# A change to a kernel

A Trainium2 kernel in raw Bass. Each change is traced through the code before it is run; then its result is given, and at the end why.

## The inputs

From the reference program:

~~~python
kernel_name = 'mk_adj_preln_d4_adj_r2_3fbf34'
~~~

The reference program's inputs, by name, type and shape:

~~~text
x: float32 [8, 1024, 64]
adj: int32 [8, 1024, 1024]
L0_gnn_W_q: float32 [64, 64]
L0_gnn_W_k: float32 [64, 64]
L0_gnn_W_v: float32 [64, 64]
L1_gnn_Wv: float32 [4, 64, 64]
L1_gnn_bv: float32 [4, 64]
L1_gnn_Wq: float32 [4, 64, 64]
L1_gnn_bq: float32 [4, 64]
L1_gnn_Wk: float32 [4, 64, 64]
L1_gnn_bk: float32 [4, 64]
L2_gnn_lin_w: float32 [64, 64]
L2_gnn_lin_b: float32 [64]
L2_gnn_W_w: float32 [64, 128]
L2_gnn_a: float32 [64, 1]
L3_gnn_W: float32 [64, 64]
L3_gnn_a: float32 [128]
L3_gnn_W_res: float32 [64, 64]
L3_gnn_gamma: float32 [64]
L3_gnn_beta: float32 [64]
~~~

## The kernel

This version passes the check below. Parts that the changes do not touch are left out, as marked.

~~~python
from contextlib import ExitStack
import concourse.bass as bass
from concourse import mybir
F32 = mybir.dt.float32
I32 = mybir.dt.int32
F16 = mybir.dt.float16
BF16 = mybir.dt.bfloat16
U8 = mybir.dt.uint8
ALU = mybir.AluOpType
ACT = mybir.ActivationFunctionType
AX = mybir.AxisListType
P = 128
BANK = 512
LN_EPS = 1e-05
MASKED = -float(2 ** 90)
SLOPE = 0.2
# ... lines 17 to 19 left out
STARTS = 1
MASK_SLOTS = 4
def wait(eng, sem, value):
    if not isinstance(value, int) or value > 0:
        eng.wait_ge(sem, value)
def hold_waits(eng, sems):
    eng.sem_inc(sems["passed"], 1)
class Shared:
    def __init__(self, nc, ctx, B, N, D):
        def sb(name, shape, dt):
            return ctx.enter_context(nc.sbuf_tensor(name, shape, dt))
        def ps(name, shape, dt):
            return ctx.enter_context(nc.psum_tensor(name, shape, dt))
        self.nc, self.B, self.N, self.D, self.NB = nc, B, N, D, N // P
        NB = self.NB
# ... lines 35 to 37 left out
        self.probs_t = sb("probs_t", [P, NB, P], F32)
        self.y = sb("y", [P, 2, NB, D], F32)
        self.centred = sb("centred", [P, NB, D], F32)
        self.square = sb("square", [P, NB, D], F32)
# ... lines 42 to 57 stand in the diff
    def block(self, b, i):
        return self.x[:, bass.ds(b, 1), i, :].rearrange("p a d -> p (a d)")
# ... lines 60 to 63 left out
def wait_for_bank(pe, s, sems, b, K, k, needs):
    if isinstance(b, int) and b == 0:
        wait(pe, sems["fill_copied"], max(k - 3, needs))
    else:
        wait(pe, sems["fill_copied"], b * K + k)
# ... lines 69 to 95 left out
def layer_norm_apply(g, s, sems, b, par, done, y_free):
# ... lines 97 to 100 left out
    s.nc.gpsimd.tensor_tensor(s.y[:, par, :, :], s.centred[:],
                              s.stat[:, 7, :].unsqueeze(2).to_broadcast([P, s.NB, s.D]),
                              ALU.mult).then_inc(sems["y_ready"], 1)
def turn_y(pe, s, par, half, bank):
    for i in range(s.NB // 2):
        last = s.nc.tensor.matmul(bank[0:s.D, i * P:(i + 1) * P], s.y[:, par, half * s.NB // 2 + i, :], s.ident[:],
                                  start=True, stop=True, skip_group_check=True)
    return last
def turn_probs(pe, s, sems, probs, u):
    pe.wait_ge(sems["probs_ready"], u + 1)
    wait(pe, sems["half0_copied"], STARTS + u)
    wait(pe, sems["half1_copied"], STARTS + u)
# ... lines 113 to 142 stand in the diff
    hold_waits(v, sems)
    s.nc.vector.tensor_tensor_reduce(out=out, in0=logits, in1=mask, scale=1.0, scalar=-3e38, op0=ALU.add,
                                     op1=ALU.max, accum_out=s.rowmax[:, slot:slot + 1])
    v.drain()
    s.nc.vector.tensor_scalar(s.negmax[:, slot:slot + 1], s.rowmax[:, slot:slot + 1], bias_scale, None,
                              ALU.mult).then_inc(sems["logits_ready"], 1)
# ... lines 149 to 160 stand in the diff
    for name in NORM_SEMS if normed else []:
        sp.sem_inc(sems[name], 2)
    for name in STARTED:
        if name in sems:
            sp.sem_inc(sems[name], STARTS)
def make_sems(nc, ctx, layer, more=()):
    return {n: ctx.enter_context(nc.semaphore(f"{layer}_{n}")) for n in UNIT_SEMS + list(more)}
def dot_layer(nc, s, layer, heads, w_dram, b_dram, adj_dram=None, x_dram=None):
    B, N, D, NB, H = s.B, s.N, s.D, s.NB, heads
    U = NB * H
    leaky = H > 1
    QK = 2 * H
    PIECES = 2
    WIDTH = s.N // PIECES
    K = 2 + PIECES * QK + H
    LOADS = 2
    AHEAD = 3
    with ExitStack() as ctx:
        def sb(name, shape, dt):
            return ctx.enter_context(nc.sbuf_tensor(f"{layer}_{name}", shape, dt))
        sems = make_sems(nc, ctx, layer, ["mask_kept0", "mask_kept1", "mask_kept2", "mask_kept3", "x_in0", "x_in1", "x_in", "relu_ready", "masked_ready", "bound_ready", "zeros_ready"]
                         + [f"adj_in{i}" for i in range(LOADS)])
        wqk = sb("wqk", [P, QK, 2, D], F32)
        wv = sb("wv", [P, H, D], F32)
        wabs = sb("wabs", [P, QK, D], F32)
        ones = sb("ones", [P, P], F32)
        bound = sb("bound", [P, 12], F32)
# ... lines 188 to 194 stand in the diff
        masked = sb("masked", [P, 2, N], F32) if leaky else None
        acc = sb("acc", [P, D], F32)
# ... lines 197 to 203 stand in the diff
        def fills_before(n):
            return min(K, n if leaky else n + n // 5)
# ... lines 206 to 208 left out
        def _(sp):
            start_sems(sp, sems, normed=adj_dram is None)
# ... lines 211 to 232 left out
                    sp.wait_ge(sems["mask_ready"], m + 1)
# ... lines 234 to 257 left out
                wait(g, sems["logits_ready"], STARTS + MASK_SLOTS * four + i + 1 - MASK_SLOTS)
                hold_waits(g, sems)
                nc.gpsimd.tensor_scalar(s.mask[:, i, :], adj32[:, i % LOADS, :], -MASKED, MASKED, ALU.mult, ALU.add
                                        ).then_inc(sems["mask_ready"], 1)
# ... lines 262 to 265 left out
                wait(g, sems["logits_ready"], STARTS + u - 1)
                nc.gpsimd.tensor_tensor(masked[:, n % 2, :], relu4[:, n % 2, :], s.mask[:, i, :], ALU.add
                                        ).then_inc(sems["masked_ready"], 1)
            def graph(b, par, last_graph):
                for n in range(U):
                    if n == 1:
                        layer_norm_centre(g, s, sems, next_norm(s, b), b + 2)
                    if n == 6:
                        layer_norm_apply(g, s, sems, next_norm(s, b), par, b + 2, b * K + 2)
                    if leaky and not (last_graph and n + 3 >= U):
                        i = ((n + 3) // H) % NB
                        mask_relu((b + (n + 3) // U) * (NB // 2) + i // 2, i % 2, n + 3, b * U + n + 3)
                    if not leaky and not (last_graph and n + AHEAD >= NB):
                        mask(b * (NB // MASK_SLOTS) + (n + AHEAD) // MASK_SLOTS, (n + AHEAD) % MASK_SLOTS)
# ... lines 280 to 296 left out
        def _(pe):
            def fill(b, par, k):
                bank = fill_bank(s, b, k)
                wait_for_bank(pe, s, sems, b, K, k, 0 if k < 2 else 2)
                if k < 2:
                    pe.wait_ge(sems["y_ready"], b + 1)
                    last = turn_y(pe, s, par, k, bank)
                elif k < 2 + PIECES * QK:
                    p, piece = divmod(k - 2, PIECES)
                    last = nc.tensor.matmul(bank[:, 0:WIDTH], wqk[:, p, :, :].rearrange("p a d -> p (a d)"),
                                            s.hT[:, piece * WIDTH:(piece + 1) * WIDTH], start=True, stop=True)
                else:
                    v = k - 2 - PIECES * QK
                    each = NB // H
                    for i in range(each):
                        j = v * each + i
                        last = nc.tensor.matmul(bank[:, i * H * D:(i + 1) * H * D], s.hT[:, j * P:(j + 1) * P],
                                                wv[:].rearrange("p h d -> p (h d)"), start=True, stop=True,
                                                skip_group_check=True)
                last.then_inc(sems["fill_ready"], 1)
            def score(b, par, n, u):
                i, h = n // H, n % H
                wait(pe, sems["logits_ready"], STARTS + u - 1)
                if n < 3:
                    pe.wait_ge(sems["fill_copied"], b * K + 2 + PIECES * QK)
# ... lines 322 to 327 left out
                last.then_inc(sems["scores_ready"], 1)
            def graph(b, par, project, last_graph):
# ... lines 330 to 337 stand in the diff
                        score(b + 1, 1 - par, n + 3 - U, u + 3)
# ... lines 339 to 354 stand in the diff
                fill(0, 0, k)
            wait(pe, sems["fill_copied"], K)
# ... lines 357 to 378 left out
            def graph(b, par, project, last_graph):
                for n in range(U):
                    u = b * U + n
                    copy_half(a, nc.scalar.copy, s, sems, 1, u)
                    if not (last_graph and n + 1 == U):
                        exponentials(a, s, sems, logits[:, (n + 1) % 2, :], probs[:, (n + 1) % 2, :],
                                     (n + 1) % 4, u + 1, exp_scale)
                    fills = steps_fills(n, project)
                    for k in fills[:1]:
                        high_part(b + 1, 1 - par, k)
                    if leaky and not (last_graph and n + 3 >= U):
                        relu(n + 3, u + 3)
                    for k in fills[1:]:
                        high_part(b + 1, 1 - par, k)
# ... lines 393 to 406 left out
        def _(v):
            def take_fill(b, par, k):
# ... lines 409 to 412 left out
                elif k < 2 + PIECES * QK:
# ... lines 414 to 420 left out
                    else:
                        last = nc.vector.tensor_tensor(kl[:, par, h, cols], bank[:, 0:WIDTH], kh[:, par, h, cols], ALU.subtract)
                else:
# ... lines 424 to 430 stand in the diff
                if leaky:
                    v.wait_ge(sems["masked_ready"], u + 1)
                    masked_max(v, s, sems, scores[n % 2], n % 4, neg_scale, logits[:, n % 2, :], masked[:, n % 2, :])
                else:
                    v.wait_ge(sems["scores_ready"], u + 1)
                    v.wait_ge(sems["mask_ready"], u + 1)
                    masked_max(v, s, sems, scores[n % 2], n % 4, neg_scale, logits[:, n % 2, :],
                               s.mask[:, n % MASK_SLOTS, :])
# ... lines 439 to 457 stand in the diff
                    nc.vector.scalar_tensor_tensor(out=leaked[:], in0=acc[:], scalar=SLOPE, in1=acc[:], op0=ALU.mult, op1=ALU.max)
                    v.drain()
                    nc.vector.scalar_tensor_tensor(out=xb, in0=leaked[:], scalar=1.0 / H, in1=xb, op0=ALU.mult, op1=ALU.add)
# ... lines 461 to 469 stand in the diff
                    if n == 0:
# ... lines 471 to 480 stand in the diff
                v.wait_ge(sems["x_in0"], 16)
                layer_norm_mean(v, s, sems, 0, 0)
# ... lines 483 to 491 left out
            nc.vector.scalar_tensor_tensor(out=wabs[:], in0=wqk[:, :, 0, :], scalar=-1.0, in1=wqk[:, :, 0, :],
                                           op0=ALU.mult, op1=ALU.max).then_inc(sems["weights_ready"], 1)
            if adj_dram is not None:
# ... lines 495 to 501 stand in the diff
            nc.vector.tensor_scalar(bound[:, 0:2].bitcast(I32), bound[:, 2:4].bitcast(I32), EXP_BITS, None, ALU.bitwise_and)
            v.drain()
# ... lines 504 to 536 left out
def additive_layer(nc, s, lin_w, lin_b, W_w, a_w):
    B, N, D, NB = s.B, s.N, s.D, s.NB
    K = 9
# ... lines 540 to 545 left out
    with ExitStack() as ctx:
        def sb(name, shape, dt):
            return ctx.enter_context(nc.sbuf_tensor(f"l2_{name}", shape, dt))
        sems = make_sems(nc, ctx, "l2", ["vector_sets", "scalar_sets", "vector_summed", "scalar_summed", "coded", "elu_parts", "elu_exp",
                                         "raw_turned", "x_added"])
# ... lines 551 to 555 left out
        ones = sb("ones", [P, P], F32)
# ... lines 557 to 562 left out
        signs = sb("signs", [P, WIN], F32)
        signs_code = sb("signs_code", [P, 2, WIN], BF16)
# ... lines 565 to 576 stand in the diff
        flat = [t[:].rearrange("p j d -> p (j d)") for t in (low, high)]
# ... lines 578 to 582 left out
        def scalar_count(u, k):
            b, n = divmod(u, NB)
# ... lines 585 to 592 stand in the diff
        def fills_of(n, project):
            return (FILLS[n], 3) if project and n in FILLS else (0, 0)
# ... lines 595 to 603 left out
                wait(sp, sems["logits_ready"], STARTS + u - 1)
                load_mask(sp, s, sems, u, u % 2)
        @block.gpsimd
        def _(g):
            def elu_add(b):
                g.wait_ge(sems["elu_exp"], b + 1)
                nc.gpsimd.tensor_tensor(high[:], high[:], low[:], ALU.add).then_inc(sems["x_added"], 1)
                g.wait_ge(sems["x_added"], STARTS + 2 * b + 1)
                nc.gpsimd.tensor_tensor(s.graph(b), s.graph(b), high[:], ALU.add).then_inc(sems["x_added"], 1)
            for b in range(B):
                layer_norm_centre(g, s, sems, next_norm(s, b), b + 2)
                layer_norm_apply(g, s, sems, next_norm(s, b), b % 2, b + 2, b * K + 2)
# ... lines 616 to 625 stand in the diff
                    last = turn_y(pe, s, par, k, bank)
                elif k < 4:
                    last = nc.tensor.matmul(bank[0:D, :], lwT[:], s.hT[:, both[k - 2]], start=True, stop=True)
                elif k < 8:
                    lhs = (w2 if k < 6 else w1)[:].rearrange("p a d -> p (a d)")
                    last = nc.tensor.matmul(bank[:], lhs, hpT[:, both[k % 2]], start=True, stop=True)
                else:
                    for j in range(NB):
                        last = nc.tensor.matmul(bank[:, j * D:(j + 1) * D], s.hT[:, j * P:(j + 1) * P], lwT[:],
                                                start=True, stop=True, skip_group_check=True)
                last.then_inc(sems["fill_ready"], 1)
            def sum_set(par, n, u, buf, k):
# ... lines 638 to 648 left out
                else:
                    at = vector_count(u, k)
                    pe.wait_ge(sems["vector_sets"], at + 1)
                    for half in range(2):
                        for part in range(2):
                            for g in range(G):
                                last = nc.tensor.matmul(s.scores[g * ROWS:(g + 1) * ROWS, buf, half, :], signs_code[:, par, window],
# ... lines 656 to 662 stand in the diff
                for half in range(2):
                    for part in range(2):
                        nc.tensor.matmul(s.scores[:, buf, half, :], quarter[:, par, :],
                                         parts(w_code[:, par, half * BANK:(half + 1) * BANK])[:, :, part],
# ... lines 667 to 704 stand in the diff
                at = scalar_count(u, k)
                wait(a, sems["scalar_summed"], at + 1 - SCALAR_RING)
                for g in range(G):
                    column = n * PAIRS + g * SETS + k
                    last = nc.scalar.activation(scalar_ring[:, at % SCALAR_RING, g, :], w[:, par, :], ACT.Relu,
                                                bias=r[:, par, column:column + 1])
                last.then_inc(sems["scalar_sets"], 1)
            def run(b, par, n, u, buf, before=True):
                slot = 1 - buf
                a.wait_ge(sems["fill_copied"], (b + 1) * K)
                for k in range(SETS):
                    if k in ON_SCALAR[n]:
                        make_set(par, n, u, k)
                    if not before:
                        continue
                    if k == EXP:
# ... lines 721 to 727 stand in the diff
                    run(b, b % 2, n, b * NB + n, n % 2, before=(b > 0 or n > 0))
            exponentials(a, s, sems, logits[:], logits[:], 1, B * NB - 1, 1.0, buffers=1)
            copy_half(a, nc.scalar.copy, s, sems, 1, B * NB - 1)
            elu_exp(a, s, sems, low, B - 1)
        @block.vector
        def _(v):
            def take_fill(b, par, k):
                bank = fill_bank(s, b, k)
                v.wait_ge(sems["fill_ready"], b * K + k + 1)
                half = slice((k % 2) * BANK, (k % 2 + 1) * BANK)
# ... lines 738 to 743 left out
                elif k < 8:
                    pairs = slice((k % 2) * BANK // 2, (k % 2 + 1) * BANK // 2)
                    for odd in range(2):
                        rows = slice(odd * D, (odd + 1) * D)
                        last = nc.vector.tensor_scalar(r[rows, par, pairs],
# ... lines 749 to 755 stand in the diff
            def find_range(par):
# ... lines 757 to 797 left out
            def run(b, par, n, u, buf, fills, before=True, encode=False):
                first, count = fills
                for k in range(SETS):
# ... lines 801 to 812 left out
                    if encode and n == 5 and k == 7:
                        find_range(1 - par)
                        wait(v, sems["x_added"], STARTS + 2 * b)
                    if encode and (n, k) in ((5, 11), (6, 11)):
                        code_half_w(1 - par, n - 5)
                    if encode and n == 7 and k == 4:
# ... lines 819 to 836 stand in the diff
                elu_parts(v, s, sems, z[:], low, high)
            def logit(buf, u):
                v.wait_ge(sems["scalar_summed"], scalar_count(u, SETS))
                v.wait_ge(sems["vector_summed"], vector_count(u, SETS))
                v.wait_ge(sems[f"mask_in{buf}"], 16 * (u // 2) + 16)
# ... lines 842 to 851 stand in the diff
            def graph(b, par):
# ... lines 853 to 858 stand in the diff
            nc.vector.memset(hpT[D:P, :], 0.0)
            nc.vector.memset(ones[:], 1.0)
# ... lines 861 to 864 left out
            nc.vector.tensor_scalar(acol[:, 1:2], acol[:, 0:1], 0.0, 2.0, ALU.is_ge, ALU.mult).then_inc(sems["weights_ready"], 1)
# ... lines 866 to 892 left out
            code_signs(0)
# ... lines 894 to 903 stand in the diff
    B, N, D, NB = s.B, s.N, s.D, s.NB
    K = 9
    with ExitStack() as ctx:
        def sb(name, shape, dt):
            return ctx.enter_context(nc.sbuf_tensor(f"l3_{name}", shape, dt))
        sems = make_sems(nc, ctx, "l3", ["relu_ready", "base_ready", "elu_parts", "elu_exp", "elu_ready", "out_mean", "out_centred",
                                         "out_square", "out_seed", "out_scaled", "x_done", "stored"])
# ... lines 911 to 915 left out
        ones = sb("ones", [P, P], F32)
        a_dst = sb("a_dst", [P, P], F32)
        whT = sb("whT", [P, N], F32)
# ... lines 919 to 925 stand in the diff
        logits = sb("logits", [P, 2, N], F32)
        probs = sb("probs", [P, 2, N], F32)
        z = sb("z", [P, 2, NB, D], F32)
        low = sb("low", [P, NB, D], F32)
# ... lines 930 to 936 stand in the diff
        @block.sync
        def _(sp):
            start_sems(sp, sems, normed=True)
            sp.wait_ge(sems["weights_ready"], 1)
            for to, at in ((w[0:D, :], w_dram), (wres[0:D, :], w_res),
# ... lines 942 to 944 left out
                sp.dma_start(to, at).then_inc(sems["weights_in"], 16)
            def store(b):
                sp.wait_ge(sems["x_done"], STARTS + b + 1)
# ... lines 948 to 969 left out
                g.wait_ge(sems["fill_copied"], b * K + 6)
                wait(g, sems["logits_ready"], STARTS + u - 1)
# ... lines 972 to 986 left out
            def graph(b, par, project, norm, first=False):
                for n in range(NB):
                    if n + 3 < NB:
                        mask(b, par, n + 3)
                    elif project:
                        mask(b + 1, 1 - par, n + 3 - NB)
                    if n == 1 and not first:
                        out_centre(b - 1)
                    if n == 2 and norm:
                        layer_norm_centre(g, s, sems, next_norm(s, b), b + 2)
                    if n == 4 and not first:
                        out_scale(b - 1)
                    if n == 6 and norm:
                        layer_norm_apply(g, s, sems, next_norm(s, b), par, b + 2, b * K + 2)
# ... lines 1001 to 1012 left out
        def _(pe):
            def fill(b, par, k):
# ... lines 1015 to 1024 left out
                else:
                    for j in range(NB):
                        nodes = slice(j * P, (j + 1) * P)
                        if k == 6:
                            out_, lhs, rhs = bank[:, j:j + 1], whT[:, nodes], acol[:, 0:1]
                        else:
# ... lines 1031 to 1059 stand in the diff
                if k in (4, 5):
                    a.wait_ge(sems["fill_ready"], b * K + k + 1)
                    nc.scalar.activation(dst[:, par, (k % 2) * BANK:(k % 2 + 1) * BANK], fill_bank(s, b, k), ACT.Copy,
                                         scale=1.0 - SLOPE).then_inc(sems["high_ready"], 1)
            def take_relu(b, par, n):
                a.wait_ge(sems["fill_copied"], b * K + 7)
                wait(a, sems["logits_ready"], STARTS + b * NB + n - 1)
                nc.scalar.activation(relu[:, n % 2, :], dst[:, par, :], ACT.Relu, bias=src[:, par, n:n + 1]
                                     ).then_inc(sems["relu_ready"], 1)
            def graph(b, par, project, first=False):
                for n in range(NB):
                    u = b * NB + n
                    copy_half(a, nc.scalar.copy, s, sems, 0, u)
                    copy_half(a, nc.scalar.copy, s, sems, 1, u)
                    if n + 1 < NB or project:
                        exponentials(a, s, sems, logits[:, (n + 1) % 2, :], probs[:, (n + 1) % 2, :], (n + 1) % 4, u + 1, 1.0)
                    if project:
                        for k in range(fills_before(n), fills_before(n + 1)):
                            dst_fill(b + 1, 1 - par, k)
                    if n + 3 < NB:
                        take_relu(b, par, n + 3)
                    elif project:
                        take_relu(b + 1, 1 - par, n + 3 - NB)
                    if n == 0 and not first:
                        elu_exp(a, s, sems, low, b - 1)
# ... lines 1085 to 1099 left out
        def _(v):
            def take_fill(b, par, k):
                bank = fill_bank(s, b, k)
                cols = slice((k % 2) * BANK, (k % 2 + 1) * BANK)
                if k in (4, 5):
                    v.wait_ge(sems["high_ready"], b * 2 + k - 4 + 1)
                    last = nc.vector.tensor_scalar(dst_slope[:, par, cols], bank[:], SLOPE, None, ALU.mult)
                else:
                    v.wait_ge(sems["fill_ready"], b * K + k + 1)
                    if k < 2:
                        last = nc.vector.tensor_scalar(s.hT[0:D, cols], bank[0:D, :], 0.0, None, ALU.max)
                    elif k < 4:
                        last = nc.vector.tensor_copy(whT[0:D, cols], bank[0:D, :])
                    elif k == 6:
# ... lines 1114 to 1120 stand in the diff
                v.wait_ge(sems["relu_ready"], u + 1)
                wait(v, sems["probs_ready"], u - 1)
# ... lines 1123 to 1131 stand in the diff
            def out_mean(b):
                wait(v, sems["x_done"], STARTS + b)
# ... lines 1134 to 1138 left out
                nc.vector.tensor_scalar(total[:, 1, :], total[:, 0, :], 1.0 / D, None, ALU.mult).then_inc(sems["out_mean"], 1)
# ... lines 1140 to 1152 left out
                nc.vector.tensor_tensor(s.graph(b), s.graph(b), total_, ALU.add).then_inc(sems["x_done"], 1)
            def elu(b, par):
                v.drain()
                wait(v, sems["x_done"], STARTS + b)
                elu_parts(v, s, sems, z[:, par, :, :], low, high)
            def graph(b, par, project, norm, first=False):
                for n in range(NB):
                    u = b * NB + n
                    fills = list(range(fills_before(n), fills_before(n + 1))) if project else []
                    if n > 0:
                        finish(par, n - 1, u - 1)
                    elif not first:
# ... lines 1165 to 1174 stand in the diff
                    if n == 1 and not first:
# ... lines 1176 to 1179 left out
                        out_seed(b - 1)
                    if n == 6 and not first:
# ... lines 1182 to 1187 stand in the diff
            nc.vector.memset(ones[:], 1.0)
            nc.vector.memset(whT[D:P, :], 0.0).then_inc(sems["weights_ready"], 1)
            v.wait_ge(sems["weights_in"], 16 * 6)
            v.drain()
            nc.vector.tensor_scalar(a_dst[:], ones[:], acol[:, 1:2], None, ALU.mult).then_inc(sems["weights_ready"], 1)
# ... lines 1193 to 1209 left out
def gnn_stack(nc, x, adj, L0_gnn_W_q, L0_gnn_W_k, L0_gnn_W_v, L1_gnn_Wv, L1_gnn_bv, L1_gnn_Wq, L1_gnn_bq,
              L1_gnn_Wk, L1_gnn_bk, L2_gnn_lin_w, L2_gnn_lin_b, L2_gnn_W_w, L2_gnn_a, L3_gnn_W, L3_gnn_a,
              L3_gnn_W_res, L3_gnn_gamma, L3_gnn_beta, out):
    B, N, D = x.shape
    H = L1_gnn_Wq.shape[0]
# ... lines 1215 to 1223 left out
def constants(nc, s):
    with nc.semaphore("zeroed") as zeroed, nc.semaphore("ones_ready") as ones_ready, nc.Block() as block:
        @block.vector
# ... lines 1227 to 1239 stand in the diff
def kernel(**inputs):
    import numpy as np
# ... lines 1242 to 1251 left out
~~~

## The check

Each version is built for the chip and then run in the instruction-level simulator with its race detector on. The run must end, and the outputs must be finite and agree with the reference within bounds. A version can fail by a data race, a semaphore race, a deadlock, NaN or inf, wrong values, a read of memory that it has not written, or a refusal by the build. The simulator fills memory that was never written with NaN and refuses most reads of bytes that still belong to an earlier tile.

## Change 1, to the kernel above

~~~diff
--- before.py
+++ after.py
@@ -42,16 +42,13 @@
         self.hT = sb("hT", [P, N], F32)
         self.stat = sb("stat", [P, 8, NB], F32)
         self.minus_half = sb("minus_half", [P, NB], F32)
-        self.turned_out = sb("turned_out", [P, P], F32)
         self.ident = sb("ident", [P, P], F32)
-        self.add_halves = sb("add_halves", [P, D], F32)
         self.rowmax = sb("rowmax", [P, 4], F32)
         self.negmax = sb("negmax", [P, 4], F32)
-        self.rowsum = sb("rowsum", [P, 4], F32)
         self.rinv = sb("rinv", [P, 4], F32)
         self.scores = ps("scores", [P, 2, 2, BANK], F32)
         self.turned = ps("turned", [P, NB, P], F32)
-        self.outT = ps("outT", [P, BANK], F32)
+        self.out = ps("unit_out", [P, BANK], F32)
         self.fill = ps("fill", [P, BANK], F32)
     def graph(self, b):
         return self.x[:, bass.ds(b, 1), :, :].rearrange("p a t d -> p (a t) d")
@@ -113,30 +110,19 @@
     for j in range(s.NB):
         last = s.nc.tensor.transpose(s.turned[:, j, :], probs[:, j * P:(j + 1) * P], s.ident[:])
     last.then_inc(sems["turned_ready"], 1)
-def probs_times_values(pe, s, sems, values, u):
+def probs_times_values(pe, s, sems, values, u, out, buffers=1):
     pe.wait_ge(sems["half0_copied"], STARTS + u + 1)
     pe.wait_ge(sems["half1_copied"], STARTS + u + 1)
-    wait(pe, sems["out_copied"], STARTS + u)
+    wait(pe, sems["unit_done"], STARTS + u + 1 - buffers)
     for j in range(s.NB):
-        half = j % 2
-        last = s.nc.tensor.matmul(s.outT[half * s.D:(half + 1) * s.D, 0:P], values[:, j, :], s.probs_t[:, j, :],
-                                  start=(j < 2), stop=(j >= s.NB - 2))
+        last = s.nc.tensor.matmul(out[:, 0:s.D + 1], s.probs_t[:, j, :], values[:, j, :], start=(j == 0),
+                                  stop=(j == s.NB - 1), skip_group_check=True)
     last.then_inc(sems["out_ready"], 1)
-def turn_out(pe, s, sems, u, fills_done, to=None, buffers=1):
-    pe.wait_ge(sems["out_copied"], STARTS + u + 1)
-    if to is None:
-        wait(pe, sems["fill_copied"], fills_done)
-    wait(pe, sems["unit_done"], STARTS + u + 1 - buffers)
-    s.nc.tensor.matmul((s.fill if to is None else to)[:, 0:s.D], s.turned_out[:], s.add_halves[:], start=True,
-                       stop=True).then_inc(sems["out_turned"], 1)
 def copy_half(eng, copy, s, sems, half, u):
     eng.wait_ge(sems["turned_ready"], STARTS + u + 1)
     n = s.NB // 2
     copy(s.probs_t[:, half * n:(half + 1) * n, :], s.turned[:, half * n:(half + 1) * n, :]
          ).then_inc(sems[f"half{half}_copied"], 1)
-def copy_out(v, s, sems, u):
-    v.wait_ge(sems["out_ready"], u + 1)
-    s.nc.vector.tensor_copy(s.turned_out[:], s.outT[:, 0:P]).then_inc(sems["out_copied"], 1)
 def load_mask(sp, s, sems, m, slot):
     sp.dma_start(s.mask[:, slot, :], s.kept_mask(m)).then_inc(sems[f"mask_in{slot}"], 16)
 def masked_max(v, s, sems, logits, slot, bias_scale, out, mask):
@@ -149,12 +135,12 @@
 def exponentials(a, s, sems, logits, probs, slot, u, scale, buffers=2):
     a.wait_ge(sems["logits_ready"], STARTS + u + 1)
     wait(a, sems["turned_ready"], STARTS + u + 1 - buffers)
-    s.nc.scalar.activation(probs, logits, ACT.Exp, bias=s.negmax[:, slot:slot + 1], scale=scale,
-                           accum_out=s.rowsum[:, slot:slot + 1]).then_inc(sems["probs_ready"], 1)
-STARTED = ["half0_copied", "half1_copied", "out_copied", "unit_done", "turned_ready", "logits_ready", "x_added", "x_done"]
+    s.nc.scalar.activation(probs, logits, ACT.Exp, bias=s.negmax[:, slot:slot + 1], scale=scale
+                           ).then_inc(sems["probs_ready"], 1)
+STARTED = ["half0_copied", "half1_copied", "unit_done", "turned_ready", "logits_ready", "x_added", "x_done"]
 NORM_SEMS = ["mean_ready", "centred_ready", "square_ready", "seed_ready", "y_ready"]
 UNIT_SEMS = ["scores_ready", "logits_ready", "probs_ready", "turned_ready", "half0_copied", "half1_copied",
-             "out_ready", "out_copied", "out_turned", "unit_done", "mask_ready", "mask_in0", "mask_in1",
+             "out_ready", "unit_done", "mask_ready", "mask_in0", "mask_in1",
              "mean_ready", "centred_ready", "square_ready", "seed_ready", "y_ready",
              "fill_ready", "high_ready", "fill_copied", "weights_in", "weights_ready", "passed"]
 def start_sems(sp, sems, normed):
@@ -188,7 +174,7 @@
         q2 = sb("q2", [P, 2, H, N], F16)
         kh = sb("kh", [P, 2, H, N], F16)
         kl = sb("kl", [P, 2, H, N], F16)
-        values = sb("values", [P, 2, NB, H, D], F32)
+        values = sb("values", [P, 2, NB, H, D + 1], F32)
         logits = sb("logits", [P, 2, N], F32)
         probs = sb("probs", [P, 2, N], F32)
         relu4 = sb("relu4", [P, 2, N], F32) if leaky else None
@@ -197,7 +183,7 @@
         leaked = sb("leaked", [P, D], F32)
         adj32 = sb("adj32", [P, 2, N], I32) if adj_dram is not None else None
         exp_scale, neg_scale = bound[:, 6:7], bound[:, 7:8]
-        unit_out = s.outT[:, P:P + D]
+        unit_out = s.out[:, 0:D + 1]
         scores = [s.scores[:, i, :, :].rearrange("p a b -> p (a b)") for i in range(2)]
         WEIGHT_LOADS = 5 * (2 if b_dram else 1)
         block = ctx.enter_context(nc.Block())
@@ -330,8 +316,6 @@
                 for n in range(U):
                     u = b * U + n
                     turn_probs(pe, s, sems, probs[:, n % 2, :], u)
-                    if n > 0:
-                        turn_out(pe, s, sems, u - 1, 0, unit_out)
                     if n + 3 < U:
                         score(b, par, n + 3, u + 3)
                     elif not last_graph:
@@ -339,16 +323,14 @@
                     fills = steps_fills(n, project)
                     for k in fills[:1]:
                         fill(b + 1, 1 - par, k)
-                    wait(pe, sems["unit_done"], STARTS + u)
                     if n == 0:
                         pe.wait_ge(sems["fill_copied"], (b + 1) * K)
-                    probs_times_values(pe, s, sems, values[:, par, :, n % H, :], u)
+                    probs_times_values(pe, s, sems, values[:, par, :, n % H, :], u, unit_out)
                     for k in fills[1:]:
                         fill(b + 1, 1 - par, k)
-                turn_out(pe, s, sems, b * U + U - 1, 0, unit_out)
             pe.wait_ge(sems["weights_ready"], 1)
             for p in range(2):
-                nc.tensor.matmul(s.outT[:, p * H * D:(p + 1) * H * D], ones[:], wabs[:, p::2, :], start=True, stop=True,
+                nc.tensor.matmul(s.out[:, p * H * D:(p + 1) * H * D], ones[:], wabs[:, p::2, :], start=True, stop=True,
                                  skip_group_check=True).then_inc(sems["bound_ready"], 1)
             pe.wait_ge(sems["weights_ready"], 2)
             for k in range(K):
@@ -424,7 +406,8 @@
                     v.wait_ge(sems["fill_ready"], b * K + k + 1)
                     each = NB // H
                     at = (k - 2 - PIECES * QK) * each
-                    last = nc.vector.tensor_copy(values[:, par, at:at + each, :, :].rearrange("p j h d -> p (j h d)"), bank[:])
+                    last = nc.vector.tensor_copy(values[:, par, at:at + each, :, 0:D],
+                                                 bank[:].rearrange("p (j h d) -> p j h d", j=each, h=H))
                 last.then_inc(sems["fill_copied"], 1)
             def logit(b, n, u):
                 wait(v, sems["probs_ready"], u - 1)
@@ -439,19 +422,20 @@
             def finish(b, n, u):
                 i, h = n // H, n % H
                 slot = n % 4
-                nc.vector.reciprocal(s.rinv[:, slot:slot + 1], s.rowsum[:, slot:slot + 1])
-                v.drain()
-                v.wait_ge(sems["out_turned"], u + 1)
+                unit = unit_out
+                v.wait_ge(sems["out_ready"], u + 1)
+                nc.vector.reciprocal(s.rinv[:, slot:slot + 1], unit[:, D:D + 1])
+                v.drain()
                 xb = s.block(b, i)
                 if not leaky:
-                    nc.vector.scalar_tensor_tensor(out=xb, in0=unit_out[:, 0:D], scalar=s.rinv[:, slot:slot + 1], in1=xb,
+                    nc.vector.scalar_tensor_tensor(out=xb, in0=unit[:, 0:D], scalar=s.rinv[:, slot:slot + 1], in1=xb,
                                                    op0=ALU.mult, op1=ALU.add).then_inc(sems["unit_done"], 1)
                     return
                 if h == 0:
-                    nc.vector.tensor_scalar(acc[:], unit_out[:, 0:D], s.rinv[:, slot:slot + 1], None, ALU.mult
+                    nc.vector.tensor_scalar(acc[:], unit[:, 0:D], s.rinv[:, slot:slot + 1], None, ALU.mult
                                             ).then_inc(sems["unit_done"], 1)
                 else:
-                    nc.vector.scalar_tensor_tensor(out=acc[:], in0=unit_out[:, 0:D], scalar=s.rinv[:, slot:slot + 1],
+                    nc.vector.scalar_tensor_tensor(out=acc[:], in0=unit[:, 0:D], scalar=s.rinv[:, slot:slot + 1],
                                                    in1=acc[:], op0=ALU.mult, op1=ALU.add).then_inc(sems["unit_done"], 1)
                 if h == H - 1:
                     v.drain()
@@ -461,9 +445,9 @@
             def graph(b, par, project, last_graph):
                 for n in range(U):
                     u = b * U + n
-                    copy_half(v, nc.vector.tensor_copy, s, sems, 0, u)
                     if n > 0:
                         finish(b, n - 1, u - 1)
+                    copy_half(v, nc.vector.tensor_copy, s, sems, 0, u)
                     if not last_graph or n + 2 < U:
                         logit(b, (n + 2) % U, u + 2)
                     fills = steps_fills(n, project)
@@ -471,10 +455,12 @@
                         layer_norm_mean(v, s, sems, next_norm(s, b), b + 2)
                     if n == 2:
                         layer_norm_scale(v, s, sems, next_norm(s, b), b + 2)
-                    copy_out(v, s, sems, u)
                     for k in fills:
                         take_fill(b + 1, 1 - par, k)
                 finish(b, U - 1, b * U + U - 1)
+            for par in range(2):
+                for j in range(NB):
+                    nc.vector.memset(values[:, par, j, :, D:D + 1], 1.0)
             nc.vector.memset(wqk[D:P, :, :, :], 0.0)
             nc.vector.memset(wv[D:P, :, :], 0.0).then_inc(sems["zeros_ready"], 1)
             if adj_dram is not None:
@@ -495,7 +481,7 @@
                 layer_norm_scale(v, s, sems, 0, 0)
             v.wait_ge(sems["bound_ready"], 2)
             for p in range(2):
-                nc.vector.tensor_reduce(bound[:, p:p + 1], s.outT[:, p * H * D:(p + 1) * H * D], AX.X, ALU.max)
+                nc.vector.tensor_reduce(bound[:, p:p + 1], s.out[:, p * H * D:(p + 1) * H * D], AX.X, ALU.max)
             v.drain()
             nc.vector.tensor_scalar(bound[:, 2:4], bound[:, 0:2], 1e-20, None, ALU.max)
             v.drain()
@@ -565,12 +551,13 @@
         quarter = sb("quarter", [P, 2, P], BF16)
         vector_ring = sb("vector_ring", [P, VECTOR_RING, G, N], F32)
         scalar_ring = sb("scalar_ring", [P, SCALAR_RING, G, N], F32)
-        values = sb("values", [P, 2, NB, D], F32)
+        values = sb("values", [P, 2, NB, D + 1], F32)
         logits = sb("logits", [P, N], F32)
         z = sb("z", [P, NB, D], F32)
         low = sb("low", [P, NB, D], F32)
         high = sb("high", [P, NB, D], F32)
         scores = [s.scores[:, i, :, :].rearrange("p a b -> p (a b)") for i in range(2)]
+        unit_out = s.out[:, 0:D + 1]
         block = ctx.enter_context(nc.Block())
         def parts(t):
             return t.bitcast(F16).rearrange("p (n two) -> p n two", two=2)
@@ -585,8 +572,8 @@
             return b * SCALAR_BEFORE[NB] + SCALAR_BEFORE[n] + sum(j in ON_SCALAR[n] for j in range(k))
         def vector_count(u, k):
             return u * SETS + k - scalar_count(u, k)
-        MAX, EXP, TURN, COPY, MULTIPLY, COPY_OUT = 3, 6, 7, 10, 11, 14
-        TURN_OUT, FINISH = 0, 1
+        MAX, EXP, TURN, COPY, MULTIPLY, FINISH = 3, 6, 7, 10, 11, 15
+        BATCH, ELU = 1, 4
         FILL_AT = {3: 0, 7: 1, 11: 2}
         TAKE_AT = {k + 3: i for k, i in FILL_AT.items()}
         FILLS = {1: 0, 2: 3, 3: 6}
@@ -616,10 +603,9 @@
                 elu_add(b)
         @block.tensor
         def _(pe):
-            def fill(b, par, k, units):
+            def fill(b, par, k):
                 bank = fill_bank(s, b, k)
                 wait_for_bank(pe, s, sems, b, K, k, 0 if k < 2 else 4 if 4 <= k < 8 else 2)
-                wait(pe, sems["unit_done"], STARTS + units)
                 both = [slice(h * BANK, (h + 1) * BANK) for h in range(2)]
                 if k < 2:
                     pe.wait_ge(sems["y_ready"], b + 1)
@@ -656,7 +642,7 @@
                                                         parts(vector_ring[:, at % VECTOR_RING, g, halves[half]])[:, :, part],
                                                         start=False, stop=(k == SETS - 1 and part == 1), skip_group_check=True)
                     last.then_inc(sems["vector_summed"], 1)
-            def run(b, par, n, u, buf, fills, issued, before=True):
+            def run(b, par, n, u, buf, fills, before=True):
                 first, count = fills
                 wait(pe, sems["logits_ready"], STARTS + u - 1)
                 pe.wait_ge(sems["coded"], b + 1)
@@ -667,38 +653,31 @@
                                          start=(part == 0), stop=False, skip_group_check=True)
                 for k in range(SETS):
                     sum_set(par, n, u, buf, k)
-                    if k == TURN_OUT and u > 1:
-                        turn_out(pe, s, sems, u - 2, issued)
                     if k in FILL_AT and FILL_AT[k] < count:
-                        fill(b + 1, 1 - par, first + FILL_AT[k], u - 1)
-                        issued += 1
+                        fill(b + 1, 1 - par, first + FILL_AT[k])
                     if not before:
                         continue
                     prev = par if n > 0 else 1 - par
                     if k == TURN:
                         turn_probs(pe, s, sems, logits, u - 1)
                     if k == MULTIPLY:
-                        probs_times_values(pe, s, sems, values[:, prev, :, :], u - 1)
-                return issued
+                        probs_times_values(pe, s, sems, values[:, prev, :, :], u - 1, unit_out)
             def graph(b, par):
-                done = (b + 1) * K if b > 0 else K
                 for n in range(NB):
                     project = b + 1 < B
-                    done = run(b, par, n, b * NB + n, n % 2, fills_of(n, project), done, before=(b > 0 or n > 0))
+                    run(b, par, n, b * NB + n, n % 2, fills_of(n, project), before=(b > 0 or n > 0))
             pe.wait_ge(sems["weights_ready"], 2)
             for i in range(3):
                 last = nc.tensor.transpose(s.fill[0:D, i * D:(i + 1) * D], raw[:, i, :], s.ident[0:D, 0:D])
             last.then_inc(sems["raw_turned"], 1)
             pe.wait_ge(sems["weights_ready"], 3)
             for k in range(K):
-                fill(0, 0, k, 0)
+                fill(0, 0, k)
             for b in range(B):
                 graph(b, b % 2)
             last = B * NB - 1
-            turn_out(pe, s, sems, last - 1, B * K)
             turn_probs(pe, s, sems, logits, last)
-            probs_times_values(pe, s, sems, values[:, 1, :, :], last)
-            turn_out(pe, s, sems, last, B * K)
+            probs_times_values(pe, s, sems, values[:, 1, :, :], last, unit_out)
         @block.scalar
         def _(a):
             def make_set(par, n, u, k):
@@ -721,7 +700,7 @@
                         exponentials(a, s, sems, logits[:], logits[:], slot, u - 1, 1.0, buffers=1)
                     if k == COPY:
                         copy_half(a, nc.scalar.copy, s, sems, 1, u - 1)
-                    if k == FINISH + 3 and n == 1 and b > 0:
+                    if k == ELU and n == 1 and b > 0:
                         elu_exp(a, s, sems, low, b - 1)
             for b in range(B):
                 for n in range(NB):
@@ -749,7 +728,7 @@
                                                        bank[rows, :].rearrange("p (n two) -> p n two", two=2)[:, :, odd],
                                                        acol[rows, 2:3], None, ALU.mult)
                 else:
-                    last = nc.vector.tensor_copy(values[:, par, :, :].rearrange("p j d -> p (j d)"), bank[:])
+                    last = nc.vector.tensor_copy(values[:, par, :, 0:D], bank[:].rearrange("p (j d) -> p j d", j=NB))
                 last.then_inc(sems["fill_copied"], 1)
             def extremes(i, part, t):
                 nc.vector.tensor_reduce(rng[:, 2 * i + part:2 * i + part + 1], t, AX.X, (ALU.max, ALU.min)[part])
@@ -819,18 +798,16 @@
                         code(r[:, 1 - par, :], r_code[:, 1 - par, :], rng[:, 10:11])
                     if encode and n == 7 and k == 11:
                         code_signs(1 - par)
-                    if k == FINISH and u > 1:
-                        finish((n - 2) % NB, buf, u - 2)
-                        if n == 1:
-                            batch_end(b - 1)
+                    if k == BATCH and n == 1 and b > 0:
+                        batch_end(b - 1)
                     if not before:
                         continue
                     if k == MAX:
                         logit(1 - buf, u - 1)
                     if k == COPY:
                         copy_half(v, nc.vector.tensor_copy, s, sems, 0, u - 1)
-                    if k == COPY_OUT:
-                        copy_out(v, s, sems, u - 1)
+                    if k == FINISH:
+                        finish((n - 1) % NB, 1 - buf, u - 1)
             def batch_end(b):
                 v.drain()
                 wait(v, sems["x_added"], STARTS + 2 * b)
@@ -842,10 +819,10 @@
                 wait(v, sems["turned_ready"], STARTS + u)
                 masked_max(v, s, sems, scores[buf], buf, -1.0, logits[:], s.mask[:, buf, :])
             def finish(n, slot, u):
-                nc.vector.reciprocal(s.rinv[:, slot:slot + 1], s.rowsum[:, slot:slot + 1])
-                v.drain()
-                v.wait_ge(sems["out_turned"], u + 1)
-                nc.vector.tensor_scalar(z[:, bass.ds(n, 1), :].rearrange("p a d -> p (a d)"), s.fill[:, 0:D],
+                v.wait_ge(sems["out_ready"], u + 1)
+                nc.vector.reciprocal(s.rinv[:, slot:slot + 1], unit_out[:, D:D + 1])
+                v.drain()
+                nc.vector.tensor_scalar(z[:, bass.ds(n, 1), :].rearrange("p a d -> p (a d)"), unit_out[:, 0:D],
                                         s.rinv[:, slot:slot + 1], None, ALU.mult).then_inc(sems["unit_done"], 1)
             def u_before(b, n):
                 return b > 0 or n > 0
@@ -853,6 +830,7 @@
                 for n in range(NB):
                     project = b + 1 < B
                     run(b, par, n, b * NB + n, n % 2, fills_of(n, project), before=u_before(b, n), encode=project)
+            nc.vector.memset(values[:, :, :, D:D + 1], 1.0)
             nc.vector.memset(lwT[D:P, :], 0.0)
             nc.vector.memset(w1[D:P, :, :], 0.0)
             nc.vector.memset(w2[D:P, :, :], 0.0)
@@ -894,10 +872,8 @@
             for b in range(B):
                 graph(b, b % 2)
             u = B * NB - 1
-            finish(NB - 2, 0, u - 1)
             logit(1, u)
             copy_half(v, nc.vector.tensor_copy, s, sems, 0, u)
-            copy_out(v, s, sems, u)
             finish(NB - 1, 1, u)
             batch_end(B - 1)
 def gat_layer(nc, s, w_dram, a_dram, w_res, gamma_dram, beta_dram, out):
@@ -919,7 +895,7 @@
         dst = sb("dst", [P, 2, N], F32)
         dst_slope = sb("dst_slope", [P, 2, N], F32)
         src = sb("src", [P, 2, NB], F32)
-        values = sb("values", [P, 2, NB, D], F32)
+        values = sb("values", [P, 2, NB, D + 1], F32)
         residual = sb("residual", [P, 2, NB, D], F32)
         relu = sb("relu", [P, 2, N], F32)
         base = sb("base", [P, 2, N], F32)
@@ -930,7 +906,7 @@
         high = sb("high", [P, NB, D], F32)
         work = sb("work", [P, 4, NB, D], F32)
         total = sb("total", [P, 8, NB], F32)
-        unit_out = [s.scores[:, 1, i, :] for i in range(2)]
+        unit_out = [s.scores[:, 1, i, 0:D + 1] for i in range(2)]
         block = ctx.enter_context(nc.Block())
         def fills_before(n):
             return min(K, (3 * n + 1) // 2)
@@ -1031,29 +1007,26 @@
                             out_, lhs, rhs = bank[:, j * D:(j + 1) * D], s.hT[:, nodes], (w if k == 7 else wres)[:]
                         last = nc.tensor.matmul(out_, lhs, rhs, start=True, stop=True, skip_group_check=True)
                 last.then_inc(sems["fill_ready"], 1)
-            def graph(b, par, project, first=False):
+            def graph(b, par, project):
                 for n in range(NB):
                     u = b * NB + n
                     fills = list(range(fills_before(n), fills_before(n + 1))) if project else []
                     turn_probs(pe, s, sems, probs[:, n % 2, :], u)
-                    if not (first and n == 0):
-                        turn_out(pe, s, sems, u - 1, 0, unit_out[(n - 1) % 2], buffers=2)
                     for k in fills[:1]:
                         fill(b + 1, 1 - par, k)
-                    probs_times_values(pe, s, sems, values[:, par, :, :], u)
+                    probs_times_values(pe, s, sems, values[:, par, :, :], u, unit_out[n % 2], buffers=2)
                     for k in fills[1:]:
                         fill(b + 1, 1 - par, k)
             pe.wait_ge(sems["weights_ready"], 2)
             for k in range(K):
                 fill(0, 0, k)
-            graph(0, 0, True, first=True)
+            graph(0, 0, True)
             with pe.Fori(0, (B - 4) // 2) as t:
                 for i in (1, 2):
                     graph(2 * t + i, i % 2, True)
             graph(B - 3, 1, True)
             graph(B - 2, 0, True)
             graph(B - 1, 1, False)
-            turn_out(pe, s, sems, B * NB - 1, 0, unit_out[1], buffers=2)
         @block.scalar
         def _(a):
             def dst_fill(b, par, k):
@@ -1114,7 +1087,7 @@
                         last = nc.vector.tensor_scalar(src[:, par, :], bank[:, 0:NB], 1.0 - SLOPE, None, ALU.mult)
                     else:
                         to = values if k == 7 else residual
-                        last = nc.vector.tensor_copy(to[:, par, :, :].rearrange("p j d -> p (j d)"), bank[:])
+                        last = nc.vector.tensor_copy(to[:, par, :, 0:D], bank[:].rearrange("p (j d) -> p j d", j=NB))
                 last.then_inc(sems["fill_copied"], 1)
             def logit(n, u):
                 v.wait_ge(sems["base_ready"], u + 1)
@@ -1123,9 +1096,9 @@
                 masked_max(v, s, sems, relu[:, n % 2, :], n % 4, -1.0, logits[:, n % 2, :], base[:, n % 2, :])
             def finish(par, n, u):
                 slot = n % 4
-                nc.vector.reciprocal(s.rinv[:, slot:slot + 1], s.rowsum[:, slot:slot + 1])
-                v.drain()
-                v.wait_ge(sems["out_turned"], u + 1)
+                v.wait_ge(sems["out_ready"], u + 1)
+                nc.vector.reciprocal(s.rinv[:, slot:slot + 1], unit_out[n % 2][:, D:D + 1])
+                v.drain()
                 nc.vector.scalar_tensor_tensor(out=z[:, par, n, :], in0=unit_out[n % 2][:, 0:D], scalar=s.rinv[:, slot:slot + 1],
                                                in1=residual[:, par, n, :], op0=ALU.mult, op1=ALU.add
                                                ).then_inc(sems["unit_done"], 1)
@@ -1165,10 +1138,7 @@
                         finish(1 - par, NB - 1, u - 1)
                     if n + 2 < NB or project:
                         logit((n + 2) % NB, u + 2)
-                    for k in fills[:1]:
-                        take_fill(b + 1, 1 - par, k)
-                    copy_out(v, s, sems, u)
-                    for k in fills[1:]:
+                    for k in fills:
                         take_fill(b + 1, 1 - par, k)
                     if n == 0 and not first:
                         elu(b - 1, 1 - par)
@@ -1182,6 +1152,7 @@
                         out_add(b - 1)
                     if n == 4 and norm:
                         layer_norm_scale(v, s, sems, next_norm(s, b), b + 2)
+            nc.vector.memset(values[:, :, :, D:D + 1], 1.0)
             nc.vector.memset(w[D:P, :], 0.0)
             nc.vector.memset(wres[D:P, :], 0.0)
             nc.vector.memset(acol[:], 0.0)
@@ -1227,13 +1198,11 @@
         def _(v):
             nc.vector.memset(s.minus_half[:], -0.5)
             nc.vector.memset(s.ident[:], 0.0).then_inc(zeroed, 1)
-            v.wait_ge(ones_ready, 2)
-            nc.vector.tensor_tensor(s.add_halves[:], s.ident[:, 0:s.D], s.ident[:, s.D:2 * s.D], ALU.add)
         @block.gpsimd
         def _(g):
             g.wait_ge(zeroed, 1)
             nc.gpsimd.affine_select(out=s.ident[:], in_=s.ident[:], compare_op=ALU.not_equal, fill=1.0, base=0,
-                                    pattern=[[-1, P]], channel_multiplier=1).then_inc(ones_ready, 2)
+                                    pattern=[[-1, P]], channel_multiplier=1).then_inc(ones_ready, 1)
 _INS = ["x", "adj", "L0_gnn_W_q", "L0_gnn_W_k", "L0_gnn_W_v", "L1_gnn_Wv", "L1_gnn_bv", "L1_gnn_Wq", "L1_gnn_bq",
         "L1_gnn_Wk", "L1_gnn_bk", "L2_gnn_lin_w", "L2_gnn_lin_b", "L2_gnn_W_w", "L2_gnn_a", "L3_gnn_W", "L3_gnn_a",
         "L3_gnn_W_res", "L3_gnn_gamma", "L3_gnn_beta"]
~~~

### Trace

1. The diff by hunk.
- Shared: `turned_out`, `add_halves`, `rowsum` go; PSUM `outT` becomes `out`, one bank.
- `probs_times_values`: `probs_t` stationary, `values` moving, output `[P, D+1]`, waits `unit_done`; `turn_out`, `copy_out` go.
- `exponentials`: no `accum_out`; `out_copied`, `out_turned` go.
- dot_layer: `values` gains column D; `unit_out = s.out[:, 0:D + 1]`; PE drops `turn_out` and one `unit_done` wait; strided value copy; `finish` waits `out_ready` and moves before `copy_half`; memsets of ones; bound uses `s.out`.
- additive_layer: same `values` and `unit_out`; `FINISH` = 15, `BATCH` = 1, `ELU` = 4; `fill` loses its `unit_done` wait; tails shortened.
- gat_layer: `values`, `unit_out` slices of `s.scores[:, 1]`, `buffers=2`, fills merged on VectorE.
- constants: `add_halves` and its wait go; `ones_ready` increments 1.

2. Arithmetic and legality. The old `add_halves` read `ident[:, D:2*D]` and the old output used partitions `half*D`, so D = 64; K and the halves of 512 give N = 1024, NB = 8. A matmul computes `lhsT.T @ rhs`: `probs_t[:, j, :]` is [keys, queries], `values[:, j, :]` is [keys, 65], so the output is [128 queries, 65]. Column 64 sums the probabilities, replacing `rowsum`. 65 fp32 is 260 bytes, inside one bank. j = 0 has `start`, j = 1..7 accumulate on columns it just wrote. `values[:, par, :, n % H, :]` has a unit last step. `reciprocal` and the scaling each take one PSUM tensor input; `rinv` is SBUF. The value copy is 4-D on both sides, 512 elements each. `values` grows by 1/64 while three tensors go, so no space sum is needed.

3. Who writes column D first? VectorE memsets at the top of each vector block. Copies write only `0:D`, disjoint bytes. Is the PE read ordered after the memset? In dot_layer the later `memset(wv...)` increments `zeros_ready`, later VectorE instructions increment `weights_ready` and `fill_copied`, and PE waits `fill_copied` at `(b + 1) * K` before the first product. The Trainium skill, "PSUM — Partial Sum Buffer", calls the VectorE queue strict FIFO and has engine-attached increments fire on completion; its warning about nops does not apply, the increments sit on datapath instructions. `memset(wqk[D:P...])` without its own increment is covered by the same chain. In layers 2 and 3 `weights_ready` follows the memset and PE waits on it before any fill.

4. The `out` bank in dot_layer. `unit_done` starts at 1. Unit 0 waits 1, unit 1 waits 2, met by `finish(0)`'s scaling, which follows `reciprocal` and `v.drain()`. `finish(u)` waits `out_ready >= u + 1`. PE write and VectorE read alternate strictly. The bound reads of `s.out` precede a `v.drain()` and VectorE's `half0_copied` increment for unit 0, which PE waits for at 2. The bank is never shared in time.

5. `probs_t` overwrite. `copy_half(u+1)` waits `turned_ready`, incremented by transposes that PE issues after product u. The Trainium skill, "TensorE: Matmul & The Clock Gate", states that matmuls start and end in program order, so product u has finished. It warns that LDWEIGHTS can be pulled ahead, and `probs_t` is now the stationary operand; product u+1's loads stand behind the sequencer waits on `half0_copied` and `half1_copied`, so they are not queued before those pass.

6. Deadlock in dot_layer? PE step n: transposes u, score u+3 (needs `logits_ready >= u + 3`, that is logit u+1, done in VectorE step n-1), fill, product u. VectorE step n: `finish(u-1)`, `copy_half(u)`, `logit(u+2)`, fills. `finish(u-1)` needs product u-1, which needs copy u-1 (step n-1) and `finish(u-2)`. The first fill of PE step n needs takes from VectorE step n-1, which wait for PE's fills of step n-1. At u = 0: PE turns, VectorE copies, product 0, VectorE step 1 finishes unit 0. The graph's last `finish` follows its last product, which needs the copies of that step and the `finish` of the unit before. Every wait points backward. `xb`, `acc` accesses keep the same increments; `rinv` slot reuse is four units apart with drains between.

7. dot_layer `values[1-par]` overwrite against products of graph b-1: takes wait `fill_ready` from PE fills issued in graph b, after those products. Closed by matmul order.

8. additive_layer bank protection. The removed `unit_done` wait in `fill` guarded `s.fill[:, 0:D]`, which `turn_out` wrote and `finish` read; `turn_out` is gone and `finish` now reads `s.out`. `turn_out` also waited `fill_copied`, guarding only its own write. Fill-bank reuse is left to `wait_for_bank`; `fill_bank` is left out. The first layer-2 product follows PE waits on `coded` and VectorE takes.

9. additive_layer schedule. In run u: PE product u-1 at k = 11 needs copies at k = 10 and `unit_done >= u`, that is `finish(u-2)` from run u-1, k = 15. VectorE `finish(u-1)` at k = 15 needs PE past `sum_set(11)`, whose sets are made earlier. Is k = 15 reached? The value of `SETS` is left out; the old `COPY_OUT` = 14 shows at least 15. If it were 15 the finishes would vanish, but 128 queries in pairs give 64 columns, `column = n * PAIRS + g * SETS + k`, and G * SETS = 64 admits 16, not 15. Run 0 has `before` false and skips `finish`. Tail: the last run finishes unit last-1, so `unit_done` reaches `STARTS + last` for the final product; `finish(NB - 1, 1, u)` closes it.

10. `z` timing. `finish(7)` of graph b-1 runs in run (b, 0) at k = 15. `batch_end(b-1)` at (n = 1, k = 1) drains, then reads `z`. The next write, `z[0]`, comes at (1, 15). Between lie `logit` at k = 3 with its `v.drain()` and the drain inside `finish`. `elu_exp` stays at k = 4, n = 1. The slot `1 - buf` is only a `rinv` column.

11. gat_layer. Product u waits `unit_done >= u`: `finish(u-2)`, the last reader of `unit_out[u % 2]`. The two slices sit in separate banks of `scores`. VectorE step n: `finish(u-1)` needs product u-1, needing ScalarE's copies and fill `fills[:1]`, whose wait `b*K + k` needs takes of step n-2. Takes of step n wait for PE's later fill after product u, needing `finish(u-2)` only; for k = 4, 5 ScalarE's `dst_fill` follows its copies and `exponentials(u+1)`, whose logit was done in step n-1. No cycle forms. `values[par]` is ready: take 7 precedes logits that gate unit 0's transposes; `fills_before` reaches 9 at n = 6, before `logit` of step 6.

12. Removed accumulator and constants. `probs_ready` fires on the activation itself. The wait on `ones_ready` is gone; `ident` readers lie in later blocks, and the old VectorE wait lay inside the same block as the write, with `add_halves` itself unsignalled to PE, so block ends already carried that order.

13. Weighing. No certain fault was found. The riskiest new access is PE's read of column D of `values`, closed by the `weights_ready` and `fill_copied` waits, followed by the single-buffered `s.out`, closed by `wait(pe, sems["unit_done"], STARTS + u + 1 - buffers)`. Remaining doubt rests on omitted lines (`SETS`, `fill_bank`, the dot_layer tail). The version should pass.

Verdict before the run: it passes the check (chance of passing: 77 in 100).

### Result

The version passed the check. It also gave the right result on a Trainium2 chip.

## Why change 1 passed

A near version failed with a data race:

~~~text
PsumBankConflict: PSUM bank conflict (core 0): PE WRITE(unit_out) and the earlier DVE READ(unit_out) both use PSUM bank 6, partitions 0-31, and nothing orders them: the earlier instruction is DVE instruction #67 and engine PE is only synchronized with DVE instructions through #66.
Prior Instruction I-2160 : DVE Reciprocal wait:S[l0_out_ready]>=R[DVE_tmp_2126] out=[dt.float32@rinv_set:[[4, 128], [1, 1]]] in=[dt.float32@unit_out_set+64:[[512, 128], [1, 1]]] 
[cut]
~~~

From that version to this one (the hunks that bear on the fault; 4 others are left out):

~~~diff
--- before.py
+++ after.py
@@ -111,5 +111,5 @@
         last = s.nc.tensor.transpose(s.turned[:, j, :], probs[:, j * P:(j + 1) * P], s.ident[:])
     last.then_inc(sems["turned_ready"], 1)
-def probs_times_values(pe, s, sems, values, u, out, buffers=2):
+def probs_times_values(pe, s, sems, values, u, out, buffers=1):
     pe.wait_ge(sems["half0_copied"], STARTS + u + 1)
     pe.wait_ge(sems["half1_copied"], STARTS + u + 1)
@@ -184,5 +184,5 @@
         adj32 = sb("adj32", [P, 2, N], I32) if adj_dram is not None else None
         exp_scale, neg_scale = bound[:, 6:7], bound[:, 7:8]
-        unit_out = [s.out[:, i * P:i * P + D + 1] for i in range(2)]
+        unit_out = s.out[:, 0:D + 1]
         scores = [s.scores[:, i, :, :].rearrange("p a b -> p (a b)") for i in range(2)]
         WEIGHT_LOADS = 5 * (2 if b_dram else 1)
@@ -326,5 +326,5 @@
                     if n == 0:
                         pe.wait_ge(sems["fill_copied"], (b + 1) * K)
-                    probs_times_values(pe, s, sems, values[:, par, :, n % H, :], u, unit_out[n % 2])
+                    probs_times_values(pe, s, sems, values[:, par, :, n % H, :], u, unit_out)
                     for k in fills[1:]:
                         fill(b + 1, 1 - par, k)
@@ -423,5 +423,5 @@
                 i, h = n // H, n % H
                 slot = n % 4
-                unit = unit_out[n % 2]
+                unit = unit_out
                 v.wait_ge(sems["out_ready"], u + 1)
                 nc.vector.reciprocal(s.rinv[:, slot:slot + 1], unit[:, D:D + 1])
@@ -446,7 +446,7 @@
                 for n in range(U):
                     u = b * U + n
-                    copy_half(v, nc.vector.tensor_copy, s, sems, 0, u)
                     if n > 0:
                         finish(b, n - 1, u - 1)
+                    copy_half(v, nc.vector.tensor_copy, s, sems, 0, u)
                     if not last_graph or n + 2 < U:
                         logit(b, (n + 2) % U, u + 2)
@@ -907,5 +907,5 @@
         work = sb("work", [P, 4, NB, D], F32)
         total = sb("total", [P, 8, NB], F32)
-        unit_out = [s.out[:, i * P:i * P + D + 1] for i in range(2)]
+        unit_out = [s.scores[:, 1, i, 0:D + 1] for i in range(2)]
         block = ctx.enter_context(nc.Block())
         def fills_before(n):
@@ -1015,5 +1015,5 @@
                     for k in fills[:1]:
                         fill(b + 1, 1 - par, k)
-                    probs_times_values(pe, s, sems, values[:, par, :, :], u, unit_out[n % 2])
+                    probs_times_values(pe, s, sems, values[:, par, :, :], u, unit_out[n % 2], buffers=2)
                     for k in fills[1:]:
                         fill(b + 1, 1 - par, k)
~~~

The riskiest place was the PSUM bank that PE writes in `probs_times_values` and VectorE reads in `finish`. The Trainium skill, "PSUM — Partial Sum Buffer", states the rule: two engines on one bank and quadrant at once collide even on disjoint columns, so the guard goes by bank, not address.

The near version kept two outputs, `s.out[:, i * P:i * P + D + 1]`, at columns 0 to 64 and 128 to 192 of one 512-column bank, with `buffers=2`. Its wait, `STARTS + u + 1 - buffers`, equals u, met by `finish(u-2)`. With `copy_half` before `finish`, nothing ordered product u after the reads of `finish(u-1)`. The message shows this: a PE write to `unit_out` against the DVE `Reciprocal` I-2160, which waits on `l0_out_ready` and reads offset 64, both in bank 6. By the skill's rule the two unordered accesses can collide on a chip too (not run).

Here dot_layer and additive_layer use the single slice `s.out[:, 0:D + 1]` with `buffers=1`. The wait becomes u + 1, met only by the scaling of `finish(u-1)`, after `reciprocal` and `v.drain()`. In dot_layer `finish` also precedes `copy_half`. gat_layer keeps `buffers=2`, sound because `s.scores[:, 1, i, 0:D + 1]` puts each buffer in its own bank.

The trace in hindsight. Step 4 decided it: the `unit_done` wait makes product u follow `finish(u-1)` on the one `out` bank. Step 11 checked that gat_layer's two buffers lie in separate banks. Step 8 rested on the left-out `fill_bank` and step 9 on the left-out `SETS`; the pass settles that `finish` at k = 15 is reached and that dropping the `unit_done` wait in `fill` opens no race. Step 12 guessed that block ends order the `ident` write; the pass bears that out. Step 13 ranked column D of `values` above `s.out`, while the near version failed on `s.out`.

To carry over. When a matmul output in PSUM is double-buffered and the PE wait is relaxed by one unit, check that the two buffers lie in different banks. Two column slices of one bank and quadrant need the product of each unit ordered against the reader of the previous unit, before it or after it.
